# A change to a kernel

A Trainium2 kernel in Tile for eight cores. Each change is traced through the code before it is run; then its result is given, and at the end why.

## The inputs

From the reference program:

~~~python
kernel_name = 'mk_conv_preact_d1_conv_nchw768_a461b6'
_drawn_inputs = setup_float32
def setup_float32(seed: int = 0):
    np.random.seed(seed)
    _w = jnp.asarray
    def _rec_inputs():
        import jax
        import jax.numpy as jnp
        _gk = jax.random.key(0)
        x = -0.0001538 + 1 * jax.random.normal(jax.random.fold_in(_gk, 1), (8, 768, 32, 32), jnp.float32)
        return x
    x = _rec_inputs()
    def _L0_conv_setup():
        import jax, jax.numpy as jnp
        import numpy as np
        HEADS = 12
        key = jax.random.key(0)
        ks = jax.random.split(key, 5)
        B, C, H, W = (8, 768, 32, 32)
        s = 1.0 / np.sqrt(C)
        x = jax.random.normal(ks[0], (B, C, H, W), dtype=jnp.float32)
        Wq = jax.random.normal(ks[1], (C, C), dtype=jnp.float32) * s
        Wk = jax.random.normal(ks[2], (C, C), dtype=jnp.float32) * s
        Wv = jax.random.normal(ks[3], (C, C), dtype=jnp.float32) * s
        Wp = jax.random.normal(ks[4], (C, C), dtype=jnp.float32) * s
        return {'x': x, 'Wq': Wq, 'Wk': Wk, 'Wv': Wv, 'Wp': Wp}
    _L0_conv_all = _L0_conv_setup()
    _L0_conv_in = {k: v for k, v in _L0_conv_all.items() if k in ('Wq', 'Wk', 'Wv', 'Wp', )}
    del _L0_conv_all
    return {
        "x": x,
        "L0_conv_Wq": _L0_conv_in["Wq"],
        "L0_conv_Wk": _L0_conv_in["Wk"],
        "L0_conv_Wv": _L0_conv_in["Wv"],
        "L0_conv_Wp": _L0_conv_in["Wp"],
    }
def setup_float32(seed=0):
    import zlib
    import numpy as np
    out = dict(_drawn_inputs(seed))
    spreads = {}
    factors = {}
    for name, (base, spread) in spreads.items():
        noise = np.random.default_rng([zlib.crc32(name.encode()), seed]).standard_normal(out[name].shape)
        drawn = base * np.exp(spread * noise) if base else spread * noise
        out[name] = jnp.asarray(drawn.astype(out[name].dtype))
    for name, factor in factors.items():
        out[name] = (out[name] * factor).astype(out[name].dtype)
    return out
def setup_inputs():
    return {k: jnp.asarray(v).astype(jnp.bfloat16) for k, v in setup_float32(0).items()}
~~~

## The kernel

This version passes the check below.

~~~python
import ml_dtypes
import numpy as np
import concourse.bass as bass
import concourse.tile as tile
from concourse import mybir
from concourse.kernels.custom_comms.operand import get_peer_info
from concourse.libnrt import PhysicalAddress
from concourse.replica_groups import logical_to_physical_core_id
BF = mybir.dt.bfloat16
F32 = mybir.dt.float32
AF = mybir.ActivationFunctionType
ALU = mybir.AluOpType
ENG = mybir.EngineType
CHUNKS = [(0, 768), (768, 256)]
JP = 2
def input_shard_spec():
    return {"x": (("core_a", "core_b", "hbm"), None, None, None)}
def kernel(tc, ins, outs):
    nc = tc.nc
    xd = ins["x"].rearrange("o (p j) h w -> p (o j) (h w)", j=6)
    outd = outs[0].rearrange("b (p j) h w -> p b j (h w)", j=6)
    wd = {k: ins["L0_conv_W" + k] for k in "qkvp"}
    ident_d = nc.inline_tensor(np.eye(128).astype(ml_dtypes.bfloat16), name="ident_c")
    grp = np.kron(np.eye(32), np.full((4, 4), 1.0 / 24)).astype(np.float32)
    grp_d = nc.inline_tensor(grp, name="grp_c")
    from contextlib import ExitStack
    es = ExitStack()
    pers = es.enter_context(tc.sbuf_pool(name="pers", bufs=1))
    psS = es.enter_context(tc.psum_pool(name="psS", bufs=2))
    psV = es.enter_context(tc.psum_pool(name="psV", bufs=1))
    psM = es.enter_context(tc.psum_pool(name="psM", bufs=2))
    ptp = es.enter_context(tc.sbuf_pool(name="ptp", bufs=6))
    atp = es.enter_context(tc.sbuf_pool(name="atp", bufs=3))
    early = ExitStack()
    ep = early.enter_context(tc.sbuf_pool(name="early", bufs=1))
    x = pers.tile([128, 6, 1024], BF, name="x")
    ident = pers.tile([128, 128], BF, name="ident")
    G = pers.tile([128, 128], F32, name="G")
    kT = pers.tile([128, 6, 1024], BF, name="kT")
    qT = pers.tile([128, 6, 1024], BF, name="qT")
    V = pers.tile([128, 8, 12, 65], BF, name="V")
    aT = pers.tile([128, 6, 1024], BF, name="aT")
    WpT = pers.tile([128, 6, 768], BF, name="WpT")
    xn = ep.tile([128, 6, 1024], BF, name="xn")
    WT = {k: ep.tile([128, 6, 768], BF, name="WT" + k) for k in "qkv"}
    Wn = {k: ep.tile([128, 24, 192], BF, name="Wn" + k) for k in "kqvp"}
    def load_w(k, c0, c1, eng):
        for P in range(4):
            if k == "p":
                src = wd[k].rearrange("(C k) (ci P i) -> P k C ci i", k=32, P=4, i=32)[P]
                for ci in range(6):
                    eng.dma_start(out=Wn[k][32 * P : 32 * P + 32, c0:c1, 32 * ci : 32 * ci + 32], in_=src[:, c0:c1, ci, :])
            else:
                src = wd[k].rearrange("(C k) (P e) -> P k C e", k=32, P=4)[P]
                eng.dma_start(out=Wn[k][32 * P : 32 * P + 32, c0:c1, :], in_=src[:, c0:c1, :])
    load_w("k", 0, 4, nc.scalar)
    for j in range(6):
        nc.sync.dma_start(out=x[:, j, :], in_=xd[:, j, :])
    load_w("q", 0, 4, nc.scalar)
    nc.sync.dma_start(out=G[:], in_=grp_d[:, :])
    nc.sync.dma_start(out=ident[:], in_=ident_d[:, :])
    load_w("v", 0, 12, nc.sync)
    load_w("k", 4, 24, nc.sync)
    load_w("q", 4, 24, nc.sync)
    load_w("v", 12, 24, nc.sync)
    load_w("p", 0, 24, nc.sync)
    nc.gpsimd.memset(V[:, :, :, 64:65], 1.0)
    epst = pers.tile([128, 1], F32, name="epst")
    nc.gpsimd.memset(epst[:], 1e-5)
    warm = pers.tile([128, 1], F32, name="warm")
    nc.scalar.activation(warm[:], epst[:], AF.Sqrt)
    def wt_unit(k, t):
        def go():
            if k == "p":
                src = Wn[k][:, 4 * t : 4 * t + 4, :].rearrange("p C (j i) -> p j C i", j=6)
                dst = WpT
            else:
                src = Wn[k][:, 4 * t : 4 * t + 4, :].rearrange("p C (i j) -> p j C i", j=6)
                dst = WT[k]
            for j in range(6):
                nc.vector.transpose(dst[:, j, 128 * t : 128 * t + 128], src[:, j])
        return go
    DT, AT = (0, 1, 3, 4), (2, 5)
    st = pers.tile([128, 8, 6], F32, name="st")
    sa = pers.tile([128, 4], F32, name="sa")
    junk = ep.tile([128, 1024], BF, name="junk")
    for i, j in enumerate(DT):
        for h in range(2):
            nc.vector.bn_stats(st[:, 2 * i + h, :], x[:, j, 512 * h : 512 * h + 512])
    for i, j in enumerate(AT):
        nc.scalar.activation(junk[:], x[:, j, :], AF.Copy, accum_out=sa[:, i : i + 1])
        nc.scalar.activation(junk[:], x[:, j, :], AF.Square, accum_out=sa[:, 2 + i : 3 + i])
    mv = pers.tile([128, 2], F32, name="mv")
    nc.vector.bn_aggr(mv[:], st[:])
    m2 = pers.tile([128, 2], F32, name="m2")
    sb = pers.tile([128, 2], F32, name="sb")
    nc.vector.tensor_reduce(sb[:], sa[:].rearrange("p (s i) -> p s i", i=2), axis=mybir.AxisListType.X, op=ALU.add)
    nc.vector.tensor_scalar(sb[:], sb[:], 1.0 / 1024, None, op0=ALU.mult)
    nc.vector.scalar_tensor_tensor(mv[:, 1:2], mv[:, 0:1], mv[:, 0:1], mv[:, 1:2], op0=ALU.mult, op1=ALU.add)
    nc.vector.scalar_tensor_tensor(m2[:], mv[:], 4.0, sb[:], op0=ALU.mult, op1=ALU.add)
    gps = psV.tile([128, 2], F32, name="pv0")
    nc.tensor.matmul(gps[:], G[:], m2[:], start=True, stop=True)
    gs = pers.tile([128, 2], F32, name="gs")
    nc.vector.tensor_copy(gs[:], gps[:])
    nvar = pers.tile([128, 1], F32, name="nvar")
    nc.vector.scalar_tensor_tensor(nvar[:], gs[:, 0:1], gs[:, 0:1], gs[:, 1:2], op0=ALU.mult, op1=ALU.subtract)
    sd = pers.tile([128, 1], F32, name="sd")
    nc.scalar.activation(sd[:], nvar[:], AF.Sqrt, bias=epst[:], scale=-1.0)
    rstd = pers.tile([128, 1], F32, name="rstd")
    nc.vector.reciprocal(rstd[:], sd[:])
    nmr = pers.tile([128, 1], F32, name="nmr")
    nc.vector.scalar_tensor_tensor(nmr[:], gs[:, 0:1], -1.0, rstd[:], op0=ALU.mult, op1=ALU.mult)
    for j in range(6):
        if j in (2, 5):
            nc.scalar.activation(xn[:, j, :], x[:, j, :], AF.Identity, bias=nmr[:], scale=rstd[:])
        else:
            nc.vector.tensor_scalar(xn[:, j, :], x[:, j, :], gs[:, 0:1], rstd[:], op0=ALU.subtract, op1=ALU.mult)
    wt_unit("k", 0)()
    wt_unit("q", 0)()
    def qk_unit(k, dst, pair, n0, w):
        def go():
            pm = psM.tile([128, w], F32, name="mt")
            for j in range(6):
                nc.tensor.matmul(pm[:], WT[k][:, j, pair * 128 : pair * 128 + 128], xn[:, j, n0 : n0 + w], start=j == 0, stop=j == 5)
            nc.vector.tensor_copy(dst[:, pair, n0 : n0 + w], pm[:])
        return go
    def v_unit(half, mt):
        def go():
            pm = psM.tile([128, 6, 64], F32, name="mt")
            for j in range(6):
                nc.tensor.matmul(pm[:], xn[:, j, mt * 128 : mt * 128 + 128], WT["v"][:, j, half * 384 : half * 384 + 384], start=j == 0, stop=j == 5)
            nc.vector.tensor_copy(V[:, mt, half * 6 : half * 6 + 6, 0:64], pm[:])
        return go
    macros = []
    for c, (n0, w) in enumerate(CHUNKS):
        nbs = w // 128
        for pair in range(6):
            blocks = [(mt, nb) for mt in range(8) for nb in range(nbs)]
            slots = [blocks[i : i + 4] for i in range(0, len(blocks), 4)]
            for i in range(0, len(slots), 2):
                macros.append((c, pair, slots[i : i + 2], i == 0, i + 2 >= len(slots)))
    first = {}
    last = {}
    fmt = {}
    for i, (c, pair, sl, _, _) in enumerate(macros):
        for q in sl:
            for mt, nb in q:
                fmt.setdefault((c, pair, mt), i)
    for i, (c, pair, _, _, _) in enumerate(macros):
        first.setdefault((c, pair), i)
        last[(c, pair)] = i
    fillers = []
    def add(dl, ea, cost, fn):
        fillers.append((dl, len(fillers), ea, cost, fn))
    for t in range(3):
        add(0.05, 0, 0, wt_unit("v", t))
    for t in range(3, 6):
        add(first[(0, 3)] - 3, 0, 0, wt_unit("v", t))
    for t in range(1, 6):
        add(first[(0, t)] - 2, 0, 0, wt_unit("k", t))
        add(first[(0, t)] - 2, 0, 0, wt_unit("q", t))
    for mt in range(8):
        add(fmt[(0, 0, mt)] + 1, 0, 1180, v_unit(0, mt))
    for mt in range(8):
        add(fmt[(0, 3, mt)] + 1, 0, 1180, v_unit(1, mt))
    for pair in range(6):
        f = first[(0, pair)]
        if pair:
            add(f, 0, 1580, qk_unit("k", kT, pair, 0, 512))
            add(f, 0, 1580, qk_unit("q", qT, pair, 0, 512))
            add(f, 0, 1580, qk_unit("q", qT, pair, 512, 512))
        add(fmt[(0, pair, 4)], 0, 1580, qk_unit("k", kT, pair, 512, 512))
    fillers = fillers
    late = []
    attn = {}
    def tr_unit(c, pair):
        n0, w = CHUNKS[c]
        nbs = w // 128
        def go():
            pm = psM.tile([128, w], BF, name="mt")
            for nb in range(nbs):
                nc.tensor.transpose(pm[:, nb * 128 : nb * 128 + 128], attn[(c, pair)][:, nb, :], ident[:])
            nc.vector.tensor_copy(aT[:, pair, n0 : n0 + w], pm[:])
        return go
    for c, (n0, w) in enumerate(CHUNKS):
        for pair in range(6):
            e = last[(c, pair)] + 2.5
            add(e + 1, e, 66 * w / 128, tr_unit(c, pair))
    for t in range(6):
        add(first[(1, 0)] - 4 + 0.2 * t, 12, 0, wt_unit("p", t))
    state = {}
    def S_mms(k):
        c, pair, slots, _, _ = macros[k]
        n0, w = CHUNKS[c]
        for si, sl in enumerate(slots):
            sp = psS.tile([128, 2, 512], F32, name="S")
            runs = []
            for i, (mt, nb) in enumerate(sl):
                if runs and runs[-1][0] == mt:
                    runs[-1][3] += 1
                else:
                    runs.append([mt, nb, i, 1])
            for mt, nb, i, cnt in runs:
                for h in range(2):
                    r = slice(64 * h, 64 * h + 64)
                    nc.tensor.matmul(
                        sp[:, h, i * 128 : (i + cnt) * 128],
                        kT[r, pair, mt * 128 : mt * 128 + 128],
                        qT[r, pair, n0 + nb * 128 : n0 + (nb + cnt) * 128],
                        start=True, stop=True,
                    )
            pt = ptp.tile([128, 2, 512], BF, name="PT")
            nc.scalar.activation(pt[:], sp[:], AF.Exp, scale=0.125)
            state[(k, si)] = pt
    pvt = {}
    def PV_mms(k):
        c, pair, slots, isf, isl = macros[k]
        n0, w = CHUNKS[c]
        nbs = w // 128
        if isf:
            pvt[0] = psV.tile([128, nbs, 65], F32, name="pv0")
            pvt[1] = psV.tile([128, nbs, 65], F32, name="pv1")
        for si, sl in enumerate(slots):
            pt = state.pop((k, si))
            for i, (mt, nb) in enumerate(sl):
                for h in range(2):
                    nc.tensor.matmul(
                        pvt[h][:, nb, :],
                        pt[:, h, i * 128 : i * 128 + 128],
                        V[:, mt, 2 * pair + h, :],
                        start=(mt == 0 and nb == 0), stop=(mt == 7 and nb == nbs - 1),
                        skip_group_check=True,
                    )
        if isl:
            at = atp.tile([128, nbs, 128], BF, name="attn")
            for h in range(2):
                rc = atp.tile([128, nbs, 1], F32, name="rc%d" % h)
                nc.vector.reciprocal(rc[:], pvt[h][:, :, 64:65])
                nc.vector.tensor_tensor(at[:, :, 64 * h : 64 * h + 64], pvt[h][:, :, 0:64], rc[:].to_broadcast([128, nbs, 64]), op=ALU.mult)
            attn[(c, pair)] = at
    def run_fillers(k, force=False):
        pass
    opened = {}
    def proj_unit(c, j, n0, w, ot, jj, off):
        def go():
            pm = psM.tile([128, w], F32, name="mt")
            for ci in range(6):
                nc.tensor.matmul(pm[:], WpT[:, ci, j : 768 : 6], aT[:, ci, n0 : n0 + w], start=ci == 0, stop=ci == 5)
            nc.vector.tensor_tensor(ot[:, jj, off : off + w], pm[:], x[:, j, n0 : n0 + w], op=ALU.add)
        return go
    ms = tc.manual_schedule(engines={ENG.PE, ENG.Activation})
    ms.__enter__()
    qk_unit("k", kT, 0, 0, 512)()
    qk_unit("q", qT, 0, 0, 512)()
    qk_unit("q", qT, 0, 512, 512)()
    NM = len(macros)
    order = sorted(fillers)
    total = sum(f[3] for f in order)
    nph1 = first[(1, 0)]
    done_cost = 0.0
    def pump(k, lim, budget):
        used = 0.0
        while order:
            f = None
            for g in order:
                if g[2] <= k:
                    f = g
                    break
            if f is None:
                break
            if f[0] > lim and used >= budget:
                break
            order.remove(f)
            f[4]()
            used += f[3]
        return used
    ph1_cost = sum(f[3] for f in order if f[0] < nph1 + 1)
    for k in range(nph1):
        if k > 0:
            pass
        S_mms(k)
        if k > 0:
            PV_mms(k - 1)
        rem = sum(f[3] for f in order if f[0] < nph1)
        pump(k, k + 1, rem / (nph1 - k))
    pump(nph1, nph1, 0)
    early.close()
    lp = es.enter_context(tc.sbuf_pool(name="late", bufs=1))
    otp = es.enter_context(tc.sbuf_pool(name="otp", bufs=1))
    pieces = []
    for c, (n0, w) in enumerate(CHUNKS):
        for j0 in range(0, 6, JP):
            rv = lp.tile([128, 7, JP * w], BF, name="rv_%d_%d" % (c, j0))
            ot = otp.tile([128, JP, w], BF, name="ot_%d_%d" % (c, j0))
            pieces.append((c, j0, rv, ot))
    def add_proj(c):
        n0, w = CHUNKS[c]
        e = last[(c, 5)] + 3.5
        for c2, j0, rv, ot in pieces:
            if c2 != c:
                continue
            for jj in range(JP):
                for o in range(0, w, 512):
                    ww = min(512, w - o)
                    order.append((NM + 1, 10000 + len(order), e, 6 * ww * 0.513, proj_unit(c, j0 + jj, n0 + o, ww, ot, jj, o)))
    add_proj(0)
    order.sort()
    for k in range(nph1, NM):
        S_mms(k)
        PV_mms(k - 1)
        rem = sum(f[3] for f in order if f[2] < NM)
        pump(k, k + 1, rem / (NM - k))
    PV_mms(NM - 1)
    pump(NM + 10, NM + 10, 0)
    add_proj(1)
    pump(NM + 10, NM + 10, 0)
    ms.__exit__(None, None, None)
    with tc.collective(replica_groups=[list(range(8))], shared_outs=[p[2][:] for p in pieces], sems=len(pieces)) as cc:
        for arm in tc.SwitchCoreId([ENG.Pool, ENG.SP], n=128):
            r = arm.logical % 8
            base = arm.logical - r
            pas = [PhysicalAddress.from_phys(logical_to_physical_core_id(base + i, arm.node_id_4), node_id=arm.node_id_4) for i in range(8)]
            if r == 0:
                cc.wait_entry_barrier(synchronizes=[p[2][:] for p in pieces])
                infos = [get_peer_info(pas[i], pas[0]) for i in range(1, 8)]
                tot = sum(bin(i.peer_dma_mask).count("1") for i in infos)
                for i, (c, j0, rv, ot) in enumerate(pieces):
                    n0, w = CHUNKS[c]
                    for jj in range(JP):
                        nc.sync.dma_start(out=outd[:, 0, j0 + jj, n0 : n0 + w], in_=ot[:, jj, :])
                    cc.wait_inc(cc.sems[i], tot, acquire=[rv[:]])
                    for jj in range(JP):
                        nc.sync.dma_start(out=outd[:, 1:8, j0 + jj, n0 : n0 + w], in_=rv[:, :, jj * w : (jj + 1) * w])
            else:
                pi = get_peer_info(pas[r], pas[0])
                for i, (c, j0, rv, ot) in enumerate(pieces):
                    cc.remote_dma(rv[:, r - 1, :], ot[:].rearrange("p j n -> p (j n)"), remote_sem=cc.sems[i], pid=pi.peer_pid, routing_id=pi.peer_routing_id, dma_engine_mask=pi.peer_dma_mask)
    es.close()
~~~

## The check

Each version is built for the chip and then run in the instruction-level simulator with its race detector on. The run must end, and the outputs must be finite and agree with the reference within bounds. A version can fail by a data race, a semaphore race, a deadlock, NaN or inf, wrong values, a read of memory that it has not written, or a refusal by the build. The simulator fills memory that was never written with NaN and refuses most reads of bytes that still belong to an earlier tile. Tile gives a tile its slot at its first write; tiles of one tag take their slots in the order in which the code first writes them, while other ready work may be reordered; a deadlock over slots is found when the kernel is built.

## Change 1, to the kernel above

~~~diff
--- before.py
+++ after.py
@@ -12,7 +12,7 @@
 ALU = mybir.AluOpType
 ENG = mybir.EngineType
 CHUNKS = [(0, 768), (768, 256)]
-JP = 2
+JP = 1
 def input_shard_spec():
     return {"x": (("core_a", "core_b", "hbm"), None, None, None)}
 def kernel(tc, ins, outs):
@@ -53,12 +53,13 @@
             else:
                 src = wd[k].rearrange("(C k) (P e) -> P k C e", k=32, P=4)[P]
                 eng.dma_start(out=Wn[k][32 * P : 32 * P + 32, c0:c1, :], in_=src[:, c0:c1, :])
-    load_w("k", 0, 4, nc.scalar)
+    Wf = {k: ep.tile([128, 768], BF, name="Wf" + k) for k in "kq"}
+    nc.sync.dma_start(out=ident[:], in_=ident_d[:, :])
     for j in range(6):
         nc.sync.dma_start(out=x[:, j, :], in_=xd[:, j, :])
-    load_w("q", 0, 4, nc.scalar)
+    for k in "kq":
+        nc.sync.dma_start(out=Wf[k][:], in_=wd[k][0:128, :])
     nc.sync.dma_start(out=G[:], in_=grp_d[:, :])
-    nc.sync.dma_start(out=ident[:], in_=ident_d[:, :])
     load_w("v", 0, 12, nc.sync)
     load_w("k", 4, 24, nc.sync)
     load_w("q", 4, 24, nc.sync)
@@ -80,7 +81,7 @@
             for j in range(6):
                 nc.vector.transpose(dst[:, j, 128 * t : 128 * t + 128], src[:, j])
         return go
-    DT, AT = (0, 1, 3, 4), (2, 5)
+    DT, AT = (0, 2, 4, 5), (1, 3)
     st = pers.tile([128, 8, 6], F32, name="st")
     sa = pers.tile([128, 4], F32, name="sa")
     junk = ep.tile([128, 1024], BF, name="junk")
@@ -90,12 +91,17 @@
     for i, j in enumerate(AT):
         nc.scalar.activation(junk[:], x[:, j, :], AF.Copy, accum_out=sa[:, i : i + 1])
         nc.scalar.activation(junk[:], x[:, j, :], AF.Square, accum_out=sa[:, 2 + i : 3 + i])
+    for k in "kq":
+        pm = psM.tile([128, 6, 128], BF, name="mt")
+        for j in range(6):
+            nc.tensor.transpose(pm[:, j, :], Wf[k][:, j:768:6], ident[:])
+        nc.scalar.activation(WT[k][:, :, 0:128], pm[:], AF.Copy)
+    sb = pers.tile([128, 2], F32, name="sb")
+    nc.vector.tensor_reduce(sb[:], sa[:].rearrange("p (s i) -> p s i", i=2), axis=mybir.AxisListType.X, op=ALU.add)
+    nc.vector.tensor_scalar(sb[:], sb[:], 1.0 / 1024, None, op0=ALU.mult)
     mv = pers.tile([128, 2], F32, name="mv")
     nc.vector.bn_aggr(mv[:], st[:])
     m2 = pers.tile([128, 2], F32, name="m2")
-    sb = pers.tile([128, 2], F32, name="sb")
-    nc.vector.tensor_reduce(sb[:], sa[:].rearrange("p (s i) -> p s i", i=2), axis=mybir.AxisListType.X, op=ALU.add)
-    nc.vector.tensor_scalar(sb[:], sb[:], 1.0 / 1024, None, op0=ALU.mult)
     nc.vector.scalar_tensor_tensor(mv[:, 1:2], mv[:, 0:1], mv[:, 0:1], mv[:, 1:2], op0=ALU.mult, op1=ALU.add)
     nc.vector.scalar_tensor_tensor(m2[:], mv[:], 4.0, sb[:], op0=ALU.mult, op1=ALU.add)
     gps = psV.tile([128, 2], F32, name="pv0")
@@ -115,8 +121,7 @@
             nc.scalar.activation(xn[:, j, :], x[:, j, :], AF.Identity, bias=nmr[:], scale=rstd[:])
         else:
             nc.vector.tensor_scalar(xn[:, j, :], x[:, j, :], gs[:, 0:1], rstd[:], op0=ALU.subtract, op1=ALU.mult)
-    wt_unit("k", 0)()
-    wt_unit("q", 0)()
+    nc.scalar.activation(warm[:], epst[:], AF.Exp)
     def qk_unit(k, dst, pair, n0, w):
         def go():
             pm = psM.tile([128, w], F32, name="mt")
@@ -187,7 +192,7 @@
             e = last[(c, pair)] + 2.5
             add(e + 1, e, 66 * w / 128, tr_unit(c, pair))
     for t in range(6):
-        add(first[(1, 0)] - 4 + 0.2 * t, 12, 0, wt_unit("p", t))
+        add(first[(1, 0)] - 14 + 2 * t, 12, 0, wt_unit("p", t))
     state = {}
     def S_mms(k):
         c, pair, slots, _, _ = macros[k]
@@ -250,8 +255,13 @@
         return go
     ms = tc.manual_schedule(engines={ENG.PE, ENG.Activation})
     ms.__enter__()
-    qk_unit("k", kT, 0, 0, 512)()
-    qk_unit("q", qT, 0, 0, 512)()
+    pk = psM.tile([128, 512], F32, name="mt")
+    pq = psM.tile([128, 512], F32, name="mt")
+    for j in (0, 1, 2, 3, 4, 5):
+        nc.tensor.matmul(pk[:], WT["k"][:, j, 0:128], xn[:, j, 0:512], start=j == 0, stop=j == 5)
+        nc.tensor.matmul(pq[:], WT["q"][:, j, 0:128], xn[:, j, 0:512], start=j == 0, stop=j == 5)
+    nc.vector.tensor_copy(kT[:, 0, 0:512], pk[:])
+    nc.scalar.activation(qT[:, 0, 0:512], pq[:], AF.Copy)
     qk_unit("q", qT, 0, 512, 512)()
     NM = len(macros)
     order = sorted(fillers)
@@ -295,7 +305,7 @@
             pieces.append((c, j0, rv, ot))
     def add_proj(c):
         n0, w = CHUNKS[c]
-        e = last[(c, 5)] + 3.5
+        e = last[(c, 5)] + 2
         for c2, j0, rv, ot in pieces:
             if c2 != c:
                 continue
~~~

### Trace

1. Hunks in diff order.
- `JP = 1`: changes the shapes and count of `rv`/`ot`, the `sems` count, and the collective's loops.
- Loads: `load_w("k", 0, 4, ...)` and the q twin go; new `Wf` tiles [128,768] BF in pool `early`; `ident` is loaded first.
- `DT, AT = (0, 2, 4, 5), (1, 3)`: who reads which `x[:, j, :]`; `st`, `sa`.
- New PE transposes into tag `mt` of psM, copied by ScalarE to `WT[k][:, :, 0:128]`; the `sb` lines move up.
- `wt_unit("k", 0)()` and the q twin go; an `Exp` on `warm` is added.
- `wt_unit("p", t)` deadlines change.
- First q/k projection: interleaved `pk`, `pq`; the `qT` copy goes to ScalarE.
- `e = last[(c, 5)] + 2` in `add_proj`, formerly `+ 3.5`.

2. `JP = 1`. `range(0, 6, 1)` gives 6 pieces per chunk, 12 in all, with 12 sems. `rv` is [128,7,768] or [128,7,256]: 6*10752 + 6*3584 = 86016 bytes, and JP = 2 gave 3*21504 + 3*7168 = 86016. The sender index `cc.sems[i]` and the receiver's wait enumerate the same `pieces` list. With `jj` only 0, `rv[:, :, 0:w]` is the whole tile, and `ot[:].rearrange("p j n -> p (j n)")` has w columns, like `rv[:, r - 1, :]`. Consistent.

3. Do any readers remain of `Wn["k"][:, 0:4]`, now unwritten? `wt_unit` for k and q is added for t = 1..5, which reads blocks 4..23, all loaded by `load_w("k", 4, 24, ...)`. v and p still load 0..24. No orphan reader.

4. Does the transpose give the same layout? Old: partition 32P+i, plane j, column 32C+k' held W[32C+k', 192P+6i+j], that is, channel 6p+j. New: `Wf[k][:, j:768:6]` takes column 6i+j for i = 0..127, and its transpose puts W[e, 6i+j] at partition i, column e. Same values, for e = 0..127.
`pm` is 6*128*2 = 1536 bytes, inside one 2 KiB bank. The Trainium skill's PSUM page says a 2-byte transpose writes two slots at a time, each at its own address where pairs are aligned and runs even; each run here is 128 elements starting at a multiple of 256 bytes. A 2-byte transpose never accumulates, so cleared bits do no harm. ScalarE may read bf16 from PSUM. `ident` is written by its DMA and `Wf` by its own.

5. Space: `early` grows by 3072 bytes. pers is about 72160, ptp 12288, atp 4800, early 81920: about 171 KB against some 208 KiB. The later phase is unchanged in total.

6. Statistics. DT and AT together cover 0..5 once each; `st` gets 4*2 = 8 entries and `sa` columns 0..3. `sb` sums two planes over 1024, and `m2 = 4*mv + sb`, with G carrying 1/24 over 4 partitions. `sb` now precedes `mv` in the code, and nothing in it reads `mv`. The `warm` write is read by nobody.

7. `pk`, `pq` in tag `mt` with two slots. The earlier tiles are the k and q transposes, each released by a ScalarE copy traced before the manual region. PE writes `pk` at j = 0, then `pq`; each has its own bank, so the two open groups do not clear each other's bits. The third projection needs a free slot of `mt`, such as `pk`'s, freed by the VectorE copy after `pk`'s stop matmul, which PE has already issued. The ScalarE `qT` copy waits only for `pq`. No cycle.

8. Deadlines of `wt_unit("p", t)`. Macro counts: chunk 0 has nbs = 6, 48 blocks, 12 slots, 6 macros per pair, so 36 macros; chunk 1 has 16 blocks, 4 slots, 2 macros per pair, so 12. Thus `first[(1, 0)]` = 36 and NM = 48. Deadlines are 22, 24, ..., 32, all at most 36, so `pump(nph1, nph1, 0)` has traced them before `early.close()`.

9. `e = last[(c, 5)] + 2`. `last[(0, 5)]` = 35, so chunk 0's projections become eligible at e = 37, formerly 38.5. `tr_unit(0, 5)`, the only writer of `aT[:, 5, 0:768]`, is added with `e = last[(c, pair)] + 2.5` = 37.5 and deadline 38.5. Can a projection be traced before it?
- `pump(36, 36, 0)`: `tr_unit(0, 5)` fails `g[2] <= k`. `tr_unit(0, 4)`, with last = 29 and deadline 32.5, is already out.
- k = 36: projections (37) and `tr_unit(0, 5)` (37.5) both fail `g[2] <= k`; `f is None` and the loop breaks.
- k = 37: the scan meets `tr_unit(0, 5)` first (deadline 38.5), but 37.5 <= 37 is false. The chunk 1 transposes begin at ea = 39.5. The first projection, deadline 49, has 37 <= 37 true and is chosen.
- Budget: rem = 396 + 5*132 + 6*(1576 + 788), about 15240; divided by 11 it is about 1385. The break test `f[0] > lim and used >= budget` is 49 > 38 and 0 >= 1385, false. So `f[4]()` runs.

10. What that call does: `proj_unit(0, 0, 0, 512, ...)` loops ci = 0..5 with `aT[:, ci, n0 : n0 + w]`. For ci = 5 it reads `aT[:, 5, 0:512]`. `aT` comes from `pers`, bufs = 1, no memset; its only writes are `tr_unit` copies, and pair 5 of chunk 0 is copied at k = 38. Could the scheduler move the write ahead? In the traced order the read comes first, so the later copy is ordered behind it, and PE order is fixed by `manual_schedule`. The read therefore always meets unwritten bytes. After this unit used = 1576 exceeds 1385, so one unit is affected: output plane j = 0, columns 0..511.

11. With the old 38.5 the first eligible trip was k = 39, after the k = 38 trip emitted `tr_unit(0, 5)`. For chunk 1, `add_proj(1)` follows `pump(NM + 10, ...)`, which has emptied the transposes, so that half is safe.

12. Weighing. Layout, space, slots and the collective close. The projection traced at k = 37 reads `aT[:, 5, 0:512]` before any write, on every core and schedule. It is no race, since the tracked order puts the copy after the read. The bytes are NaN filled, so NaN would follow into `ot` and the output, but the unwritten read is the fault met first. The forecast is a failure by a read of never-written memory, with NaN as its other face.

Verdict before the run: it reads memory that it has not written, or goes out of bounds (chance of passing: 3 in 100).

### Result

The version read memory that it had not written, or went out of bounds.

~~~text
concourse.bass_interp.WorkerFailure: Worker process crashed during simulation: 1 (exit code 1), 2 (exit code 1), 3 (exit code 1), 4 (exit code 1), 5 (exit code 1), 6 (exit code 1), 7 (exit code 1), 8 (exit code 1)
Worker 1 raised RuntimeError: Attempt to read data for sbuf tensor aT_121 (id: 12) accessed memory that's uninitialized
(The other workers' errors are in this exception's `raised`, and on stderr.)
~~~

## Trying a fix

Steps 9 and 10 found it: the message's `aT_121` is the `aT` whose pair 5 `proj_unit` reads at k = 37, before `tr_unit(0, 5)`, eligible from 37.5. The repair needs e at 38, where the deadline sort puts the transpose first; that still keeps an earlier start.

~~~diff
--- before.py
+++ after.py
@@ -306,5 +306,5 @@
     def add_proj(c):
         n0, w = CHUNKS[c]
-        e = last[(c, 5)] + 2
+        e = last[(c, 5)] + 3
         for c2, j0, rv, ot in pieces:
             if c2 != c:
~~~

At k = 38 both kinds are eligible, and deadline 38.5 sorts before 49, so `tr_unit(0, 5)` is traced before any projection and its copy writes `aT[:, 5, 0:768]`. Projections still start one trip before the old k = 39. They add no tile or slot, and `mt` rotates as before. What remains is a second fault hidden by the crash, in the new weight transposes or in the twelve-piece collective; the layout and counts agree, so this weighs little. Chance of passing: 91 in 100.

The patched version passed the check.

The run confirms that the patched version passes, the twelve-piece collective and the new weight transposes included, though no run tested those hunks alone; it was not run on a chip. The patch cures the fault. It gives up the trip k = 37 for chunk 0's projections and keeps k = 38, one before the old start. On the same line `+ 2.5` would, by the code, also do: it gives 37.5, first met at k = 38. So the repair does not need e at exactly 38, as the try says; any e above 37 and up to 38 gives the same first trip.

## Why change 1 failed

The deciding rule is the code's own trace order. `pump` takes the first entry of `order` with `g[2] <= k`, so a deadline orders only units that are already eligible. Before the change, the offset `+ 3.5` kept every projection of chunk 0 until after the trip that traced chunk 0's last transpose. By the code, a chip (not run) would be harmed too: stale SBUF would enter the sum for plane 0.

The trace in hindsight. Step 9 decided it, with the break test false at `used` = 0. Its figures recount: rem = 396 + 660 + 14183, about 15240, over 11 about 1385. The failing run settles the read in step 10; the message does not confirm the unit or the columns. The patched version passed with one offset raised, which bears out the cause. Step 5's 171 KB also recounts.

To carry over. When a change lowers the earliest-trip number of a consumer in a hand-written trace-order queue, or raises a producer's, compare the consumer's number with that of every producer of the bytes it reads, at the first integer trip where either becomes eligible. Where both become eligible on the same trip, the deadline sort has to put the producer first.
